# A change to a kernel

A Trainium2 kernel in Tile. Each change is traced through the code before it is run; then its result is given, and at the end why.

## The inputs

From the reference program:

~~~python
kernel_name = 'mk_adaln_ffn_d2_seqx_r4_bd91c2'
~~~

The reference program's inputs, by name, type and shape:

~~~text
x: float32 [128, 64, 1024]
cond_128: float32 [128, 128]
fside_S_0: float32 [64]
L0_cond_W0: float32 [128, 128]
L0_cond_b0: float32 [128]
L0_cond_W1: float32 [128, 128]
L0_cond_b1: float32 [128]
L0_cond_W2: float32 [128, 8]
L0_cond_b2: float32 [8]
L0_cond_weight: float32 [8, 64, 64, 1]
L0_cond_bias_k: float32 [8, 64]
L0_ffn_W_base: float32 [1024, 1024]
L0_ffn_b_base: float32 [1024]
L0_ffn_W_gate: float32 [8, 1024]
L0_ffn_W_thr: float32 [1, 1024]
L0_ffn_b_thr: float32 [1]
L0_ffn_A: float32 [8, 16, 1024]
L0_ffn_B: float32 [8, 1024, 16]
L1_cond_weight: float32 [64, 16, 9]
L1_cond_c_weight: float32 [64, 128]
L1_ffn_gate_w: float32 [8, 1024]
L1_ffn_base_w: float32 [1024, 1024]
L1_ffn_base_b: float32 [1024]
L1_ffn_lora_A: float32 [8, 16, 1024]
L1_ffn_lora_B: float32 [8, 1024, 16]
~~~

## The kernel

This version passes the check below. Parts that the changes do not touch are left out, as marked.

~~~python
# ... lines 1 to 3 stand in the diff
from concourse import mybir
from concourse.masks import make_identity
# ... lines 6 to 11 stand in the diff
AX = mybir.AxisListType
PSUM = bass.MemoryType.PSUM
DRAM = bass.MemoryType.DRAM
P = 128
H = 1024
KC = H // P
KH = KC // 2
NBLK = 64
NSUP = NBLK // 2
E = 8
ER = 128
NG = ER + 10
CUT = {
# ... lines 25 to 27 left out
NR = 292
NCOL = 2 * 290 + 2 * 292
PIECE = 73
@with_exitstack
def two_layers(
    ctx: ExitStack,
    tc: tile.TileContext,
# ... lines 35 to 41 stand in the diff
    lb0: bass.AP,
    toep: bass.AP,
    w1a: bass.AP,
    w1b: bass.AP,
    bias1: bass.AP,
    lb1: bass.AP,
    out: bass.AP,
):
    nc = tc.nc
# ... lines 51 to 56 stand in the diff
    res = ctx.enter_context(tc.tile_pool(name="res", bufs=2))
    ps_m = ctx.enter_context(tc.tile_pool(name="ps_m", bufs=2, space=PSUM))
    ps_c = ctx.enter_context(tc.tile_pool(name="ps_c", bufs=6, space=PSUM))
    def psm(name):
# ... lines 61 to 85 stand in the diff
            (0, P), (P, 2 * P), (2 * P, 3 * P), (3 * P, 3 * P + E), (3 * P + E, 3 * P + E + 64),
            (3 * P + E + 64, 3 * P + E + 65), (3 * P + E + 65, 3 * P + E + 66),
# ... lines 88 to 94 stand in the diff
    nc.gpsimd.iota(iota, pattern=[[1, E]], base=0, channel_multiplier=0, allow_small_or_imprecise_dtypes=True)
    diag = const.tile([P, 8, P], F32, name="diag", tag="toep")
    nc.gpsimd.memset(diag[:, 0:4], 0.0)
    nbthr = const.tile([P, 1], F32, name="nbthr")
    nc.vector.tensor_scalar_mul(nbthr, bthr_sb, -1.0)
    def xtile(name, slot):
        return xin.tile([P, 8 * (P + 1)], F32, name=name, tag=f"x{slot}")
    def load_x(i):
        t = xtile(f"x_{i}", i // 2 % 2)
        nc.sync.dma_start(out=t[:, 0:H], in_=x[i])
        return t[:, 0:H]
    def split(t, raw, c):
        nc.scalar.copy(t[:, 0, c], raw)
        nc.vector.tensor_sub(t[:, 1, c], raw, t[:, 0, c].bitcast(F32))
    class Weights:
        SUMS = {5: (0, 1), 6: (3, 5), 7: (3, 0), 4: (2, 6)}
# ... lines 111 to 160 stand in the diff
            self.w = {
                (g, p): dram.tile([P, 2, KH * CUT[g][0]], F32, name=f"wd{g}{p}") for g in "ab" for p in (4, 5, 6, 7)
            }
            self.queue = []
            self.pair = 3
            self.steps = self.all()
        def slot(self, i, k=1):
            v = self.room[:, i * PIECE : (i + k) * PIECE]
            return v if k == 1 else v.rearrange("p (k c) -> p k c", k=k)
        def later(self, out, in_):
            self.queue.append((out, in_))
        def split(self, s, dst, c0, m):
            i = self.pair
            self.pair = 8 - i
            hi, lo = self.slot(i)[:, 0:m], self.slot(i + 1)[:, 0:m]
            nc.vector.tensor_copy(hi.bitcast(FR), s)
            nc.vector.tensor_sub(lo.bitcast(FR), s, hi)
            self.later(dst[:, :, c0 : c0 + m], self.slot(i, 2)[:, :, 0:m])
        def all(self):
            units = [(W, c) for W in (W1a, W1b) for c in range(0, KH * W.n, PIECE)]
            def load(i, u, q):
                if u < len(units):
                    W, c = units[u]
                    m = min(PIECE, KH * W.n - c)
                    self.later(self.slot(i)[:, 0:m], W.src[:, q, c : c + m])
            for i in range(3):
                load(i, 0, i)
            yield
            yield
            for u, (W, c) in enumerate(units):
                m = min(PIECE, KH * W.n - c)
                s0, s1, s2 = (self.slot(i)[:, 0:m] for i in range(3))
                nc.gpsimd.tensor_sub(s0, s1, s0)
                yield
                self.split(s0, self.w[W.g, 5], c, m)
                nc.gpsimd.tensor_sub(s1, s2, s1)
                nc.gpsimd.tensor_sub(s0, s2, s0)
                load(2, u, 3)
                yield
                self.split(s1, self.w[W.g, 7], c, m)
                load(1, u + 1, 1)
                yield
                self.split(s0, self.w[W.g, 6], c, m)
                nc.gpsimd.tensor_sub(s2, s2, s0)
                load(0, u + 1, 0)
                yield
                self.split(s2, self.w[W.g, 4], c, m)
                load(2, u + 1, 2)
                yield
        def step(self):
            for out_, in_ in self.queue:
# ... lines 212 to 219 stand in the diff
        nc.scalar.dma_start(out=t, in_=src.partition_broadcast(P))
        return t
    order = tc.manual_schedule()
    order.__enter__()
    def spin(name, n):
        t = psc(name)
        for _ in range(n):
            nc.tensor.matmul(t, lhsT=warm[:, 0:P], rhs=warm, start=True, stop=True)
    W0a = Weights(w0a, 0, "a")
# ... lines 229 to 312 stand in the diff
        def __init__(self, name):
            self.name = name
            self.op = {}
# ... lines 316 to 324 stand in the diff
            nc.scalar.copy(h, self.t[p])
            l = half.tile([P, KH, P], FR, name=f"l{p}_{self.name}", tag="l" + p)
            nc.vector.tensor_sub(l, self.t[p], h.bitcast(F32))
            self.op[p] = (h, l)
        def s1(self, eng=nc.gpsimd):
            self.new("S1")
            eng.tensor_add(self.t["S1"], self.t["A21"], self.t["A22"])
        def s2(self):
            self.t["S2"] = t = self.t["A11"]
            nc.vector.tensor_sub(t, self.t["S1"], t)
        def s3(self):
            self.t["S3"] = t = self.t["A21"]
            nc.vector.tensor_sub(t, self.t["A11"], t)
# ... lines 338 to 366 stand in the diff
        wt = w[p]
        for k in range(KH):
            for m, (lhs, rhs) in enumerate(((h, 0), (h, 1), (l, 0))):
                nc.tensor.matmul(
                    ps[:, 0:n], lhsT=lhs[:, k], rhs=wt[:, rhs, k],
                    start=first and k == 0 and m == 0, stop=k == KH - 1 and m == 2,
                    skip_group_check=not first,
                )
    class Nothing:
        def __getattr__(self, name):
            return lambda *_: None
    class Pair:
        def __init__(self, src, layer, Wa, Wb, B, gating):
            self.name = src.name
            self.src = src
            self.W, self.B = {"a": Wa, "b": Wb}, B
            self.gating = gating
            self.bank = {}
            self.r = {}
            self.hw = {}
# ... lines 387 to 392 left out
        def rtile(self, g, what, bufs=1):
# ... lines 394 to 398 left out
        def part(self, g, what):
            n = CUT[g][0]
            nc.vector.tensor_add(self.rtile(g, what), self.bank[g + "Y"][:, 0:n], self.r[g + "p1"][:, 0:n])
# ... lines 402 to 433 left out
        def moe(self, g, b):
            t, d = {"X": (0, 0), "Z": (0, 1), "V": (1, 0), "Y": (1, 1)}[b]
            n, _, off = CUT[g]
# ... lines 437 to 444 left out
        def add_resid(self, eng, dst, g, t, d, other=None):
# ... lines 446 to 453 left out
        def done(self, g, b):
# ... lines 455 to 457 left out
            if b == "X":
                self.rtile(g, "c11", 2)
                dst = self.r[g + "c11"]
                self.add_resid(nc.vector, dst, g, 0, 0, self.bank[g + "X"])
            else:
                dst = src = self.r[g + {"Z": "r1", "V": "r2", "Y": "p1"}[b]]
                if g + b == "bZ":
                    self.rtile(g, "c11", 2)
                    dst = self.r[g + "c11"]
                nc.vector.tensor_add(dst[:, o:m], self.bank[g + b][:, o:m], src[:, o:m])
            self.src.store(t, c0, c1, dst[:, o:m])
    def pieces(v, row, c0, c1):
        _, nrow, width = v.shape
# ... lines 471 to 485 left out
    def gate0(nm, g):
# ... lines 487 to 497 left out
        ad = small.tile([P, E], F32, name=f"ad_{nm}", tag="ad")
        nc.vector.tensor_scalar(ad, ex, er, th, ALU.mult, ALU.subtract)
        nc.vector.tensor_scalar_max(ad, ad, 0.0)
        ws = small.tile([P, 1], F32, name=f"ws_{nm}", tag="ws")
        nc.vector.tensor_reduce(ws, ad, AX.X, ALU.add)
        wz = small.tile([P, 1], F32, name=f"wz_{nm}", tag="wz")
        nc.vector.scalar_tensor_tensor(wz, ws, 0.0, ws, ALU.is_equal, ALU.add)
        nc.vector.reciprocal(wz, wz)
        w = small.tile([P, E], F32, name=f"w_{nm}", tag="wt")
        nc.vector.tensor_scalar(w, ad, wz, 2.0, ALU.mult, ALU.mult)
        return w
    class Source0(Tokens):
        def __init__(self, j):
            super().__init__(f"a{j}")
            self.rows = aggb
            self.j = j
            self.x = {}
            self.ab = {}
        def loads(self, after=None):
# ... lines 517 to 529 stand in the diff
        def block(self, t, n):
            p = (("A11", "A12"), ("A21", "A22"))[t][n]
            self.new(p)
            m = psm(f"mx_{self.name}_{t}_{n}")
            xt = self.x[t]
            dg = diag[:, 2 * (self.j % 2) + t, :]
            for q in range(KH):
                k = KH * n + q
                nc.tensor.matmul(
                    m[:, q * P : (q + 1) * P], lhsT=xt[:, k * P : (k + 1) * P], rhs=dg, start=True, stop=True
                )
            nc.vector.tensor_add(
                self.t[p],
                m.rearrange("p (k c) -> p k c", k=KH),
                self.ab[t].unsqueeze(1).to_broadcast([P, KH, P]),
            )
        def plus(self, t):
            nc.gpsimd.tensor_add(self.x[t], self.x[t], bias0_sb)
# ... lines 548 to 556 left out
    def gate1(nm, g):
# ... lines 558 to 574 left out
        nc.vector.scalar_tensor_tensor(
            o2, iota, ix[:, 1:2], w2.to_broadcast([P, E]), ALU.is_equal, ALU.mult
        )
        w = small.tile([P, E], F32, name=f"w_{nm}", tag="wt")
        nc.vector.tensor_add(w, o1, o2)
        return w
    class Source1(Tokens):
        def __init__(self, j):
            super().__init__(f"b{j}")
            self.rows = ctxb
            self.j = j
            self.x = {}
            self.ab = {}
            self.r = {}
        def loads(self):
            for t in (1, 0):
                i = 2 * self.j + t
                xf = xtile(f"xc_{i}", 0)
                xc = xf.rearrange("p (s t) -> p s t", s=8)
                nc.gpsimd.memset(xc[0:64, :, 0:1], 0.0)
                nc.gpsimd.memset(xc[64:128, :, P : P + 1], 0.0)
                v = x1[i].rearrange("(g c) s t -> s c g t", c=16)
                for s in range(8):
# ... lines 598 to 603 stand in the diff
            for t in (0, 1):
                i = 2 * self.j + t
                r = xtile(f"xr_{i}", 1)
                rv = r[:, 0:H].rearrange("p (s t) -> p s t", s=8)
                nc.sync.dma_start(out=rv[:, 4:8], in_=x1[i][:, 0:4])
                nc.sync.dma_start(out=rv[:, 0:4], in_=x1[i][:, 4:8])
                self.r[t] = r[:, 0:H]
        def residual_plus(self):
            for t in (0, 1):
                nc.gpsimd.tensor_add(self.r[t], self.r[t], bias1_sb)
        def block(self, t, n):
            lo_, hi_ = (("A11", "A12"), ("A21", "A22"))[t]
            if n == 0:
                self.new(lo_)
                self.new(hi_)
            m = psm(f"cv_{self.name}_{t}_{n}")
            xc = self.x[t]
            for g in range(4):
                for j in range(2):
                    nc.tensor.matmul(
                        m[:, g * P : (g + 1) * P],
                        lhsT=xc[:, 4 * n + g, j : j + P],
                        rhs=toep_sb[:, g, j, :],
                        start=j == 0,
                        stop=j == 1,
                    )
            mv = m.rearrange("p (g q o) -> p g q o", g=4, q=8)
            bv = self.ab[t][:, 64 * n : 64 * n + 64].rearrange("p (g o) -> p g o", g=4).unsqueeze(2)
            for q0, p in ((0, lo_), (KH, hi_)):
                nc.vector.tensor_add(
                    self.t[p][:, :, 64 * n : 64 * n + 64].rearrange("p q (g o) -> p g q o", g=4),
                    mv[:, :, q0 : q0 + KH],
                    bv.to_broadcast([P, 4, KH, 16]),
                )
        def resid(self, t, c0, c1):
# ... lines 639 to 656 stand in the diff
        pr.prod("a", 6)
        pr.part("a", "r1")
        at("a6")
        pr.prod("a", 2)
        pr.gate(0)
        pr.src.residual_plus()
        at("a2")
        pr.prod("a", 7)
        pr.part("a", "r2")
        pr.rest("a")
        at("a7")
        pr.prod("a", 5)
        pr.both("a")
        at("a5")
        pr.prod("a", 4)
        pr.turn(0)
        pr.gate(1)
# ... lines 674 to 681 stand in the diff
        pr.prod("b", 4)
        nxt.block(1, 0)
        nxt.block(1, 1)
        nxt.load_ab(0)
        pr.turn(1)
        at("b4")
        pr.prod("b", 1)
        pr.keep("b")
        nxt.s1()
        nxt.parts("A22")
        for b in "VY":
            pr.moe("a", b)
            pr.done("a", b)
        at("b1")
        pr.prod("b", 6)
        pr.part("b", "r1")
        pr.rest("b")
        nxt.block(0, 0)
        nxt.block(0, 1)
        nxt.plus(1)
        at("b6")
        pr.prod("b", 2)
        nxt.parts("A11")
        nxt.s3()
        nxt.s2()
        at("b2")
        pr.prod("b", 7)
        pr.part("b", "r2")
        nxt.parts("S2")
        at("b7")
        pr.prod("b", 5)
        pr.both("b")
        nxt.plus(0)
        nxt.parts("A12")
        for b in "XV":
            pr.moe("b", b)
            pr.done("b", b)
        nxt.s4()
        at("b5")
        pr.prod("b", 3)
        nxt.parts("S3")
        for b in "YZ":
            pr.moe("b", b)
            pr.done("b", b)
# ... lines 726 to 872 stand in the diff
        src = nxt
    order.__exit__(None, None, None)
def _layout(a):
    import numpy as np
    f = {k: np.asarray(v) for k, v in a.items()}
    perm = np.arange(H).reshape(P, 8)[:, [4, 5, 6, 7, 0, 1, 2, 3]].T.reshape(-1)
    major = np.arange(H).reshape(P, 8).T.reshape(-1)
    def weights(base, low, gates, order, rows):
        bt = base.T[:, order]
        head = np.zeros((H, NG), np.float32)
        head[:, 0:ER] = low.reshape(ER, H).T
        n = ER
        for g in gates:
            head[:, n : n + g.shape[0]] = g.T
            n += g.shape[0]
        res = []
        for g in "ab":
            n, halves, _ = CUT[g]
            q = np.zeros((2, 2, P, KH, n), np.float32)
            for d, (o, c0, c1) in enumerate(halves):
                w = np.zeros((H, n), np.float32)
                if o:
# ... lines 895 to 904 stand in the diff
        for n, halves, off in CUT.values():
            for d, (o, c0, c1) in enumerate(halves):
                res[:, off + d * n + o : off + d * n + o + c1 - c0] = bt[:, c0:c1]
        return res
    w0 = weights(
        f["L0_ffn_W_base"], f["L0_ffn_A"], [f["L0_ffn_W_gate"], f["L0_ffn_W_thr"]], perm,
        lambda w: w.reshape(2, KH, P, -1).transpose(0, 2, 1, 3),
    )
    ident = np.arange(H)
    w1 = weights(
        f["L1_ffn_base_w"], f["L1_ffn_lora_A"], [f["L1_ffn_gate_w"]], ident,
        lambda w: w.reshape(P, 2, KH, -1).transpose(1, 0, 2, 3),
    )
    mw = f["L0_cond_weight"][..., 0]
    cw = f["L1_cond_weight"].reshape(4, 16, 16, 9)
    toep = np.zeros((8, 16, 4, 2, 8, 16), np.float32)
    for s in range(8):
        for j in range(2):
            for p in range(8):
                k = 8 * j + s - p
                if 0 <= k <= 8:
                    toep[s, :, :, j, p, :] = cw[:, :, :, k].transpose(2, 0, 1)
    d = {
        "x": f["x"].reshape(NBLK, P, H),
        "chain": np.concatenate(
            [
                f["cond_128"].T, f["L0_cond_W0"], f["L0_cond_W1"], f["L0_cond_W2"], f["L1_cond_c_weight"].T,
                f["L0_cond_b0"].reshape(P, 1), f["L0_cond_b1"].reshape(P, 1),
            ],
# ... lines 934 to 947 stand in the diff
    return {k: np.ascontiguousarray(v) for k, v in d.items()}
def kernel(**inputs):
    import concourse.bacc as bacc
    from concourse.bass_utils import run_bass_kernel_spmd as run
    nc = bacc.Bacc("TRN2", target_bir_lowering=False, num_devices=1)
    arrays, args = {}, []
    for name, a in _layout(inputs).items():
        arrays[f"in_{name}"] = a
        args.append(nc.dram_tensor(f"in_{name}", a.shape, mybir.dt.from_np(a.dtype), kind="ExternalInput").ap())
    args.append(nc.dram_tensor("out_0", (NBLK, P, H), F32, kind="ExternalOutput").ap())
    with tile.TileContext(nc) as tc:
        two_layers(tc, *args)
    r = run(nc, [arrays], core_ids=[0])
    return r.results[0]["out_0"].reshape(P, 64, H)
~~~

## The check

Each version is built for the chip and then run in the instruction-level simulator with its race detector on. The run must end, and the outputs must be finite and agree with the reference within bounds. A version can fail by a data race, a semaphore race, a deadlock, NaN or inf, wrong values, a read of memory that it has not written, or a refusal by the build. The simulator fills memory that was never written with NaN and refuses most reads of bytes that still belong to an earlier tile. Tile gives a tile its slot at its first write; tiles of one tag take their slots in the order in which the code first writes them, while other ready work may be reordered; a deadlock over slots is found when the kernel is built.

## Change 1, to the kernel above

~~~diff
--- before.py
+++ after.py
@@ -1,3 +1,4 @@
+import itertools
 from contextlib import ExitStack
 import concourse.bass as bass
 import concourse.tile as tile
@@ -6,6 +7,7 @@
 from concourse._compat import with_exitstack
 F32 = mybir.dt.float32
 FR = mybir.dt.float32r
+BF = mybir.dt.bfloat16
 U32 = mybir.dt.uint32
 AF = mybir.ActivationFunctionType
 ALU = mybir.AluOpType
@@ -35,7 +37,9 @@
     x: bass.AP,
     chain: bass.AP,
     rows: bass.AP,
-    mixwb: bass.AP,
+    mixi: bass.AP,
+    mixw: bass.AP,
+    mixb: bass.AP,
     w0a: bass.AP,
     w0b: bass.AP,
     bias0: bass.AP,
@@ -51,6 +55,7 @@
     const = ctx.enter_context(tc.tile_pool(name="const", bufs=1))
     dram = ctx.enter_context(tc.tile_pool(name="dram", bufs=1, space=DRAM))
     wa_pool = ctx.enter_context(tc.tile_pool(name="wa", bufs=1))
+    wb_pool = ctx.enter_context(tc.tile_pool(name="wb", bufs=1))
     xin = ctx.enter_context(tc.tile_pool(name="xin", bufs=2))
     half = ctx.enter_context(tc.tile_pool(name="half", bufs=1))
     small = ctx.enter_context(tc.tile_pool(name="small", bufs=2))
@@ -61,25 +66,35 @@
         return ps_m.tile([P, 512], F32, name=name, tag="m")
     def psc(name):
         return ps_c.tile([P, 512], F32, name=name, tag="c")
-    start = tc.tile_pool(name="start", bufs=1)
-    startup = start.__enter__()
-    warm = startup.tile([P, 512], mybir.dt.bfloat16, name="warm")
+    def room(pool, tag):
+        return pool.tile([P, 2, KH * CUT[tag[1]][0]], F32, name=f"room_{tag}_{next(serial)}", tag=tag)
+    serial = itertools.count()
+    warm = res.tile([P, 512], BF, name="warm", tag="c11", bufs=2)
     nc.vector.memset(warm, 0.0)
-    hot = startup.tile([P, 1], F32, name="hot")
+    scratch = const.tile([P, 2 * NCOL], F32, name="scratch", tag="lora")
+    taken = 0
+    def take(n):
+        nonlocal taken
+        taken += n
+        return scratch[:, taken - n : taken]
+    hot = take(1)
     nc.scalar.activation(hot, warm[:, 0:1], AF.Gelu)
-    chain_sb = startup.tile([P, 3 * P + E + 64 + 2], F32, name="chain_sb")
+    chain_sb = take(3 * P + E + 64 + 2)
     nc.sync.dma_start(out=chain_sb, in_=chain)
-    mixwb_sb = startup.tile([P, 64 * 65], F32, name="mixwb_sb")
-    nc.gpsimd.memset(mixwb_sb[:, 0 : 32 * 65], 0.0)
-    nc.vector.memset(mixwb_sb[:, 32 * 65 :], 0.0)
-    for q in range(4):
-        nc.sync.dma_start(out=mixwb_sb[0:E, q * 1040 : (q + 1) * 1040], in_=mixwb[:, q * 1040 : (q + 1) * 1040])
-    attT = startup.tile([P, P], F32, name="attT")
-    nc.vector.memset(attT, 0.0)
-    rows_sb = startup.tile([P, E + 64], F32, name="rows_sb")
+    rows_sb = take(E + 64)
     nc.scalar.dma_start(out=rows_sb, in_=rows[0 : E + 64].partition_broadcast(P))
     bthr_sb = const.tile([P, 1], F32, name="bthr_sb")
     nc.scalar.dma_start(out=bthr_sb, in_=rows[E + 64 :].partition_broadcast(P))
+    mixi_sb = take(E * 64)
+    nc.sync.dma_start(out=mixi_sb, in_=mixi)
+    mix_room = room(wb_pool, "wb2").rearrange("p a c -> p (a c)")[:, 0:2048].rearrange("p (a c) -> p a c", a=4)
+    mixw_sb, agg = mix_room[:, 0:2], mix_room[:, 2:4]
+    nc.gpsimd.memset(mixw_sb, 0.0)
+    mixb_sb = take(64)
+    nc.vector.memset(mixb_sb, 0.0)
+    nc.sync.dma_start(out=mixb_sb[0:E], in_=mixb)
+    attT = take(P)
+    nc.vector.memset(attT, 0.0)
     cond_sb, cW0_sb, cW1_sb, cW2_sb, cwT_sb, cb0_sb, cb1_sb = (
         chain_sb[:, c0:c1]
         for c0, c1 in (
@@ -88,7 +103,6 @@
         )
     )
     cb2_sb, fs_sb = rows_sb[:, 0:E], rows_sb[:, E : E + 64]
-    mixw_sb, mixb_sb = mixwb_sb[:, 0 : 64 * 64], mixwb_sb[:, 64 * 64 :]
     ident = const.tile([P, P], F32, name="ident")
     make_identity(nc, ident)
     iota = const.tile([P, E], F32, name="iota")
@@ -111,50 +125,45 @@
         def __init__(self, src, layer, g):
             self.src, self.layer, self.g = src, layer, g
             self.n = CUT[g][0]
+            self.pool = wa_pool if g == "a" else wb_pool
             self.w = {}
             self.raw = {}
         def __getitem__(self, p):
             return self.w[p]
-        def alloc(self, pool, ps=range(1, 8)):
-            for p in ps:
-                self.w[p] = pool.tile(
-                    [P, 2, KH, self.n], FR, name=f"w{self.layer}{self.g}{p}", tag=f"w{self.g}{p}"
-                )
-        def load(self, ks, room, q0=0):
-            nq = room.shape[2]
-            for i, k in enumerate(ks):
-                nc.sync.dma_start(out=room[:, i], in_=self.src[k][:, q0 : q0 + nq])
-            for q in range(nq):
-                self.raw[(1, 0, 3, 2)[q0 + q], ks] = room[:, :, q]
-        def sum(self, p, ks, room=None, eng=nc.gpsimd):
+        def alloc(self, p):
+            self.w[p] = self.pool.tile(
+                [P, 2, KH, self.n], FR, name=f"w{self.layer}{self.g}{p}", tag=f"w{self.g}{p}"
+            )
+        def view(self, r):
+            return r[:, 0 : KH * self.n].rearrange("p (k c) -> p k c", k=KH)
+        def load(self, p, r, eng=nc.sync):
+            eng.dma_start(out=r[:, 0 : KH * self.n], in_=self.src[:, (1, 0, 3, 2).index(p)])
+            self.raw[p] = self.view(r)
+        def sum(self, p, r=None):
             a, b = self.SUMS[p]
-            if room is None:
-                room = self.raw[a if p == 4 else b, ks]
-            eng.tensor_sub(room, self.raw[a, ks], self.raw[b, ks])
-            self.raw[p, ks] = room
-        def move(self, p, ks, room):
-            nc.scalar.copy(room, self.raw[p, ks])
-            self.raw[p, ks] = room
-        def split(self, p, ks):
-            split(self.w[p], self.raw[p, ks], slice(ks[0], ks[-1] + 1))
+            r = self.raw[a if p in (4, 6) else b] if r is None else self.view(r)
+            nc.gpsimd.tensor_sub(r, self.raw[a], self.raw[b])
+            self.raw[p] = r
+        def split(self, p):
+            self.alloc(p)
+            for k in range(0, KH, 2):
+                split(self.w[p], self.raw[p][:, k : k + 2], slice(k, k + 2))
     class Lora:
         def __init__(self, src, name):
             self.src, self.name = src, name
-        def load(self):
+        def load(self, r, eng=nc.sync):
+            self.raw = r[:, 0:NCOL]
+            eng.dma_start(out=self.raw, in_=self.src)
+        def split(self):
+            self.alloc()
+            split(self.t, self.raw, slice(0, NCOL))
+        def alloc(self):
             self.t = const.tile([P, 2, NCOL], FR, name=self.name, tag="lora")
-            for g in "ab":
-                n, _, off = CUT[g]
-                for d in range(2):
-                    c = slice(off + d * n, off + d * n + n)
-                    r = res.tile([P, NR], F32, name=f"{self.name}{off}_{d}", tag="c11", bufs=2)
-                    nc.sync.dma_start(out=r[:, 0:n], in_=self.src[:, c])
-                    split(self.t, r[:, 0:n], c)
-        def load_at(self, room):
-            self.raw = room
-            nc.sync.dma_start(out=room, in_=self.src)
-        def split(self):
-            self.t = const.tile([P, 2, NCOL], FR, name=self.name, tag="lora")
-            split(self.t, self.raw, slice(0, NCOL))
+        def part(self, i):
+            c = slice(i * NCOL // 4, (i + 1) * NCOL // 4)
+            r = res.tile([P, NR], F32, name=f"{self.name}{i}", tag="c11", bufs=2)[:, 0 : NCOL // 4]
+            nc.sync.dma_start(out=r, in_=self.src[:, c])
+            split(self.t, r, c)
     class Ahead:
         def __init__(self):
             self.room = diag[:, 4:8].rearrange("p k c -> p (k c)")
@@ -212,8 +221,8 @@
                 nc.scalar.dma_start(out=out_, in_=in_)
             self.queue = []
             next(self.steps, None)
-        def fetch(self, W, pool, p):
-            W.alloc(pool, (p,))
+        def fetch(self, W, p):
+            W.alloc(p)
             nc.gpsimd.dma_start(out=W[p], in_=self.w[W.g, p].rearrange("p h (k c) -> p h k c", k=KH))
     def bias_row(src, name):
         t = const.tile([P, H], F32, name=name, tag="bias")
@@ -229,84 +238,110 @@
     W0b = Weights(w0b, 0, "b")
     W1a = Weights(w1a, 1, "a")
     W1b = Weights(w1b, 1, "b")
-    W0a.alloc(wa_pool)
-    K01, K23 = (0, 1), (2, 3)
-    for ks in (K01, K23):
-        W0a.load(ks, startup.tile([P, 2, 4, W0a.n], F32, name=f"st0a{ks[0]}"))
-    xs = {t: load_x(t) for t in (1, 0)}
-    queue = [(p, ks) for p in (1, 2, 3, 6, 7, 5, 4) for ks in (K01, K23)]
-    def fill(n):
-        for _ in range(min(n, len(queue))):
-            W0a.split(*queue.pop(0))
+    B0 = Lora(lb0, "lora0")
+    B1 = Lora(lb1, "lora1")
+    r4, r6, r1, r5, r7 = (room(wb_pool, f"wb{p}") for p in (4, 6, 1, 5, 7))
+    xs = {}
+    W0a.load(1, r4[:, 0])
+    xs[1] = load_x(1)
+    W0a.load(0, r4[:, 1])
+    W0a.load(3, r6[:, 0])
+    xs[0] = load_x(0)
+    W0a.load(2, r6[:, 1])
+    for q in range(2):
+        nc.sync.dma_start(out=mixw_sb[0:E, q], in_=mixw[:, q * 512 : (q + 1) * 512])
+    W0b.load(1, r5[:, 0])
+    W0b.load(0, r5[:, 1])
+    W0b.load(3, r7[:, 0])
+    W0b.load(2, r7[:, 1])
+    bias0_sb = bias_row(bias0, "bias0_sb")
     spin("spin0", 8)
     hid = psm("hid0")
     nc.tensor.matmul(hid[:, 0:P], lhsT=cW0_sb, rhs=cond_sb, start=True, stop=True)
-    h1 = startup.tile([P, P], F32, name="h1")
+    h1 = take(P)
     nc.scalar.activation(h1, hid[:, 0:P], AF.Gelu, bias=cb0_sb)
     spin("spin1", 1)
     hid = psm("hid1")
     nc.tensor.matmul(hid[:, 0:P], lhsT=cW1_sb, rhs=h1, start=True, stop=True)
-    h2 = startup.tile([P, P], F32, name="h2")
+    h2 = take(P)
     nc.scalar.activation(h2, hid[:, 0:P], AF.Gelu, bias=cb1_sb)
     nc.scalar.activation(hot, h2[:, 0:1], AF.Exp)
     spin("spin2", 1)
     lg_ps = psm("lg_ps")
     nc.tensor.matmul(lg_ps[:, 0:E], lhsT=h2, rhs=cW2_sb, start=True, stop=True)
     spin("spin3", 6)
-    lg = startup.tile([P, E], F32, name="lg")
+    sel = take(2 * P).rearrange("p (t b c) -> p t b c", t=2, b=2)
+    nc.vector.tensor_copy(
+        sel, ident[:, 0:4].rearrange("p (t b) -> p t b", t=2).unsqueeze(3).to_broadcast([P, 2, 2, 64])
+    )
+    lg = take(E)
     nc.vector.tensor_add(lg, lg_ps[:, 0:E], cb2_sb)
-    nmx = startup.tile([P, 1], F32, name="nmx0")
+    nmx = take(1)
     nc.vector.tensor_reduce(nmx, lg, AX.X, ALU.max, negate=True)
-    fill(1)
-    att = startup.tile([P, E], F32, name="att")
-    asum = startup.tile([P, 1], F32, name="asum")
+    att, asum = take(E), take(1)
     nc.scalar.activation(att, lg, AF.Exp, bias=nmx, accum_out=asum)
-    arec = startup.tile([P, 1], F32, name="arec")
+    arec = take(1)
     nc.vector.reciprocal(arec, asum)
     nc.vector.tensor_scalar_mul(att, att, arec)
-    fill(1)
+    bc_ps = psm("bc_ps")
+    for t in range(2):
+        nc.tensor.matmul(
+            bc_ps[:, t * E : (t + 1) * E], lhsT=sel[:, t].rearrange("p b c -> p (b c)"), rhs=att,
+            start=True, stop=True,
+        )
     at_ps = psm("at_ps")
     nc.tensor.transpose(at_ps[0:E, 0:P], att, ident)
+    bc = take(2 * E)
+    nc.vector.tensor_copy(bc, bc_ps[:, 0 : 2 * E])
     nc.vector.tensor_copy(attT[0:E], at_ps[0:E, 0:P])
-    spin("spin4", 2)
+    W0a.split(1)
+    def first_mix(t):
+        acc = take(64)
+        m = mixi_sb.rearrange("p (e o) -> p e o", e=E)
+        for e in range(E):
+            s = bc[:, t * E + e : t * E + e + 1]
+            if e == 0:
+                nc.vector.tensor_scalar_mul(acc, m[:, e], s)
+                continue
+            for r0, r1_, dst in (
+                ((0, P, acc),)
+                if e < E - 1
+                else ((0, 64, diag[0:64, t, 0:64]), (64, P, diag[64:P, t, 64:P]))
+            ):
+                nc.vector.scalar_tensor_tensor(
+                    dst, m[r0:r1_, e], s[r0:r1_], acc[r0:r1_], ALU.mult, ALU.add
+                )
+    ab0 = take(2 * P)
     ab_ps = psm("ab_ps")
-    nc.tensor.matmul(ab_ps[:, 0:64], lhsT=attT, rhs=mixb_sb, start=True, stop=True)
-    ab = startup.tile([P, 64], F32, name="ab")
-    nc.vector.tensor_copy(ab, ab_ps[:, 0:64])
+    for b in range(4):
+        nc.tensor.matmul(
+            ab_ps[:, b * 64 : b * 64 + 64], lhsT=attT[:, b : b + 1].to_broadcast([P, P]), rhs=mixb_sb,
+            start=True, stop=True,
+        )
+    nc.tensor.matmul(ab_ps[:, 256:320], lhsT=attT, rhs=mixb_sb, start=True, stop=True)
+    nc.tensor.matmul(ab_ps[:, 320:384], lhsT=cond_sb, rhs=cwT_sb, start=True, stop=True)
+    first_mix(1)
+    nc.vector.tensor_copy(ab0, ab_ps[:, 0:256])
+    first_mix(0)
+    ab, cx = take(64), take(64)
+    nc.vector.tensor_copy(ab, ab_ps[:, 256:320])
+    nc.vector.tensor_add(cx, ab_ps[:, 320:384], fs_sb)
     aggb = dram.tile([NBLK, P], F32, name="aggb")
     nc.scalar.dma_start(out=aggb.rearrange("n (b o) -> (n b) o", b=2), in_=ab)
-    for ks in (K01, K23):
-        W0a.sum(5, ks)
-        W0a.sum(6, ks, startup.tile([P, 2, W0a.n], F32, name=f"ts0a{ks[0]}"))
-    agg = startup.tile([P, 64, 64], F32, name="agg")
-    av = agg.rearrange("b i o -> b (i o)")
-    for q in range(8):
-        mp = psc(f"mp_{q}")
-        nc.tensor.matmul(mp, lhsT=attT, rhs=mixw_sb[:, q * 512 : (q + 1) * 512], start=True, stop=True)
-        if q % 2:
-            nc.vector.tensor_copy(av[:, q * 512 : (q + 1) * 512], mp)
-        else:
-            nc.scalar.copy(av[:, q * 512 : (q + 1) * 512], mp)
-        if q % 2:
-            fill(1)
-    cx_ps = psm("cx_ps")
-    nc.tensor.matmul(cx_ps[:, 0:64], lhsT=cond_sb, rhs=cwT_sb, start=True, stop=True)
-    spin("spin5", 8)
-    cx = startup.tile([P, 64], F32, name="cx")
-    nc.vector.tensor_add(cx, cx_ps[:, 0:64], fs_sb)
     ctxb = dram.tile([NBLK, P], F32, name="ctxb")
-    for t in (1, 0):
-        for b in range(2):
-            nc.sync.dma_start(
-                out=diag[64 * b : 64 * b + 64, t, 64 * b : 64 * b + 64], in_=agg[2 * t + b : 2 * t + b + 1]
-            )
+    nc.scalar.dma_start(out=ctxb.rearrange("n (b o) -> (n b) o", b=2), in_=cx)
+    for p in (5, 6, 7):
+        W0a.sum(p, r1[:, 0] if p == 6 else None)
     aggd = dram.tile([P, 64, 64], F32, name="aggd")
-    nc.sync.dma_start(out=aggd, in_=agg)
-    nc.scalar.dma_start(out=ctxb.rearrange("n (b o) -> (n b) o", b=2), in_=cx)
-    for p in (7, 4):
-        for ks in (K01, K23):
-            W0a.sum(p, ks)
-    fill(4)
+    def mixing(q):
+        mp = psm(f"mp_{q}")
+        nc.tensor.matmul(mp, lhsT=attT, rhs=mixw_sb[:, q % 2], start=True, stop=True)
+        nc.scalar.copy(agg[:, q % 2], mp)
+        nc.sync.dma_start(
+            out=aggd.rearrange("b i o -> b (i o)")[:, q * 512 : (q + 1) * 512], in_=agg[:, q % 2]
+        )
+        if q < 6:
+            nc.sync.dma_start(out=mixw_sb[0:E, q % 2], in_=mixw[:, (q + 2) * 512 : (q + 3) * 512])
     x1 = [dram.tile([P, KC, P], F32, name=f"x1_{i}", tag=f"x1_{i}") for i in range(NBLK)]
     SLOT = {"A21": "ta", "A22": "tb", "A12": "tb", "S1": "tc", "A11": "td"}
     class Tokens:
@@ -316,9 +351,9 @@
             self.t = {}
         def new(self, p):
             self.t[p] = half.tile([P, KH, P], F32, name=f"{p}_{self.name}", tag=SLOT[p])
-        def load_ab(self, t, pool=None):
+        def load_ab(self, t):
             i = 2 * self.j + t
-            self.ab[t] = (pool or res).tile([P, P], F32, name=f"ab{t}_{self.name}", tag=f"ab{t if pool else 0}", bufs=1)
+            self.ab[t] = res.tile([P, P], F32, name=f"ab{t}_{self.name}", tag="ab", bufs=1)
             nc.sync.dma_start(out=self.ab[t], in_=self.rows[i].partition_broadcast(P))
         def parts(self, p):
             h = half.tile([P, KH, P], FR, name=f"h{p}_{self.name}", tag="h" + p)
@@ -338,29 +373,6 @@
         def s4(self):
             self.t["S4"] = t = self.t["A12"]
             nc.vector.tensor_sub(t, t, self.t["S2"])
-        def all(self, fill):
-            self.block(0, 0)
-            self.parts("A11")
-            self.block(1, 0)
-            self.block(1, 1)
-            self.s1(nc.vector)
-            self.parts("A22")
-            self.s3()
-            self.s2()
-            self.parts("S2")
-            self.block(0, 1)
-            fill(1)
-            self.parts("A12")
-            fill(1)
-            self.s4()
-            self.parts("S3")
-            fill(1)
-            self.parts("S1")
-            fill(1)
-            self.parts("S4")
-            fill(10)
-            self.plus(1)
-            self.plus(0)
     LEFT = {1: "A11", 2: "A12", 3: "S4", 4: "A22", 5: "S1", 6: "S2", 7: "S3"}
     def prod(p, ps, tok, w, n, first):
         h, l = tok.op[LEFT[p]]
@@ -517,13 +529,11 @@
             for t in (1, 0):
                 i = 2 * self.j + t
                 self.x[t] = load_x(i)
-            self.mixing()
+            if self.j > 1:
+                self.mixing()
         def mixing(self):
             for t in (1, 0):
                 i = 2 * self.j + t
-                if self.j == 0:
-                    self.load_ab(t, startup)
-                    continue
                 dg = diag[:, 2 * (self.j % 2) + t, :]
                 for b in range(2):
                     nc.sync.dma_start(out=dg[64 * b : 64 * b + 64, 64 * b : 64 * b + 64], in_=aggd[2 * i + b])
@@ -598,6 +608,8 @@
                     o = 1 if s < 4 else 0
                     nc.sync.dma_start(out=xc[16 * s : 16 * s + 16, :, o : o + P], in_=v[s])
                 self.x[t] = xc
+                if t and not self.j:
+                    nc.sync.dma_start(out=toep_sb, in_=toep)
         def plus(self, t):
             pass
         def residual(self):
@@ -639,18 +651,17 @@
             return pieces(self.r[t].rearrange("p (s t) -> p t s", s=8), lambda u: u, c0, c1)
         def store(self, t, c0, c1, src):
             nc.sync.dma_start(out=out[2 * self.j + t][:, c0:c1], in_=src)
-    def run_pair(pr, nxt, steps=None, late=False):
+    def run_pair(pr, nxt, steps=None):
         steps = steps or {}
         def at(place):
             for f in steps.get(place, ()):
                 f()
         def loads():
+            nxt.load_ab(1)
             nxt.loads()
-            nxt.load_ab(1)
         pr.src.residual()
         at("a0")
-        if not late:
-            loads()
+        loads()
         pr.prod("a", 1)
         pr.keep("a")
         at("a1")
@@ -674,8 +685,6 @@
         at("a4")
         pr.prod("a", 3)
         at("a3")
-        if late:
-            loads()
         for b in "XZ":
             pr.moe("a", b)
             pr.done("a", b)
@@ -726,147 +735,101 @@
         nxt.parts("S1")
         nxt.parts("S4")
         at("b3")
-    src = Source0(0)
+    src, second = Source0(0), Source0(1)
     src.x = xs
-    src.mixing()
-    bias0_sb = bias_row(bias0, "bias0_sb")
-    src.all(fill)
-    B0 = Lora(lb0, "lora0")
-    B0.load()
-    start.__exit__(None, None, None)
-    wb_pool = ctx.enter_context(tc.tile_pool(name="wb", bufs=1))
-    K0, K1, K2, K3 = ((k,) for k in range(KH))
-    class Second:
-        def __init__(self, W, slot):
-            self.W, self.slot = W, slot
-        def spare(self, t):
-            r = half.tile([P, KH * P], F32, name=f"st{self.W.layer}{t}{len(self.W.raw)}", tag=t)
-            return r[:, 0 : self.W.n].unsqueeze(1)
-        def load0(self):
-            W = self.W
-            for ks in (K0, K1):
-                t = xtile(f"st{W.layer}{ks[0]}", self.slot)
-                W.load(ks, t[:, 0 : 3 * W.n].rearrange("p (k q c) -> p k q c", k=1, q=3))
-        def load1(self):
-            W = self.W
-            self.own = wb_pool.tile([P, 2, 4, W.n], F32, name=f"st{W.layer}w", tag="wb5")
-            W.load(K23, self.own[:, :, 0:2])
-            W.load(K23, self.own[:, :, 2:3], 3)
-            for ks, t, q in ((K0, "tc", 3), (K1, "td", 3), (K2, "ta", 2), (K3, "tb", 2)):
-                W.load(ks, self.spare(t).unsqueeze(1), q)
-        def sums0(self):
-            W = self.W
-            for i, ks in enumerate((K0, K1)):
-                W.sum(5, ks, self.own[:, i, 3:4])
-                t = res.tile([P, NR], F32, name=f"ws{W.layer}{i}", tag="c11", bufs=2)
-                W.sum(6, ks, t[:, 0 : W.n].unsqueeze(1))
-                W.sum(7, ks)
-        def raws0(self):
-            W = self.W
-            for p in (2, 1, 3):
-                for ks in (K0, K1):
-                    W.split(p, ks)
-            for ks in (K0, K1):
-                W.sum(4, ks, eng=nc.vector)
-        def rest0(self):
-            W = self.W
-            for p in (6, 7, 4):
-                for ks in (K0, K1):
-                    W.split(p, ks)
-            for ks, t in ((K0, "tc"), (K1, "td")):
-                W.move(5, ks, self.spare(t))
-        def raws1(self):
-            W = self.W
-            W.split(1, K23)
-            W.sum(5, K23)
-            W.split(2, K23)
-            for i, ks in enumerate((K2, K3)):
-                W.split(3, ks)
-                for p in (0, 1, 2, 5):
-                    W.raw[p, ks] = W.raw[p, K23][:, i : i + 1]
-                t = res.tile([P, NR], F32, name=f"ws{W.layer}{i + 2}", tag="c11", bufs=2)
-                W.sum(6, ks, t[:, 0 : W.n].unsqueeze(1))
-                W.sum(4, ks)
-                W.sum(7, ks)
-        def rest1(self):
-            W = self.W
-            for ks, t in ((K2, "ta"), (K3, "tb")):
-                W.move(5, ks, self.spare(t))
-            for p in (6, 4, 7):
-                for ks in (K2, K3):
-                    W.split(p, ks)
-            W.alloc(wb_pool, (5,))
-            for ks in (K0, K1, K2, K3):
-                W.split(5, ks)
-    two0 = Second(W0b, 1)
-    two0.load0()
+    src.ab = {t: ab0[:, t * P : (t + 1) * P] for t in range(2)}
+    src.block(1, 0)
+    src.block(1, 1)
+    src.s1(nc.vector)
+    src.block(0, 0)
+    src.parts("A11")
+    mixing(0)
+    mixing(1)
+    src.s3()
+    src.s2()
+    src.parts("S2")
+    W0a.split(6)
+    src.parts("A22")
+    src.block(0, 1)
+    src.parts("A12")
+    W0a.split(2)
+    W0a.sum(4)
+    def step(*fs):
+        return [lambda: [f() for f in fs]]
+    def spare():
+        W = W0b
+        rooms = [half.tile([P, KH * P], F32, name=f"room_{t}", tag=t) for t in ("ta", "tb", "tc", "td")]
+        for k, r in enumerate(rooms):
+            nc.scalar.copy(r[:, 0 : W.n], W.raw[5][:, k])
+        W.raw[5] = rooms
+    def split5():
+        W = W0b
+        W.alloc(5)
+        for k in range(KH):
+            split(W[5], W.raw[5][k][:, 0 : W.n], k)
+    def part(W, p):
+        return lambda: W.split(p)
+    def total(W, p):
+        return lambda: W.sum(p)
+    def left(p):
+        return lambda: src0.parts(p)
+    src0 = src
     steps0 = {
-        "a0": [lambda: W0b.alloc(wb_pool, (1, 2, 3, 4, 6, 7)), two0.load1, two0.sums0],
-        "a1": [two0.raws0],
-        "a6": [two0.rest0],
-        "a2": [two0.raws1],
-        "a7": [two0.rest1],
+        "a1": step(lambda: mixing(2), lambda: mixing(3), left("S3"), part(W0a, 7), part(W0b, 1), total(W0b, 5)),
+        "a6": step(lambda: mixing(4), lambda: mixing(5), left("S1"), part(W0a, 5), part(W0b, 3), total(W0b, 7), total(W0b, 6)),
+        "a2": step(
+            lambda: mixing(6), lambda: mixing(7), part(W0a, 4), part(W0b, 2), total(W0b, 4),
+            lambda: src0.plus(1), lambda: src0.plus(0),
+        ),
+        "a7": step(second.mixing, src0.s4, left("S4"), part(W0a, 3), B0.alloc, lambda: B0.part(0), lambda: B0.part(1)),
+        "a4": step(part(W0b, 4), lambda: B0.part(2), lambda: B0.part(3)),
+        "a3": step(spare, part(W0b, 6), part(W0b, 7), split5),
     }
-    B1 = Lora(lb1, "lora1")
     ahead = Ahead()
-    class Change:
-        def __init__(self):
-            self.raw = {}
-        def load(self, pool, tag, *ws):
-            room = pool.tile([P, 2, KH * CUT[tag[1]][0]], F32, name=f"st_{tag}", tag=tag)
-            for i, (W, p) in enumerate(ws):
-                r = room[:, i, 0 : KH * W.n].rearrange("p (k c) -> p k c", k=KH)
-                nc.sync.dma_start(
-                    out=r, in_=W.src[:, {1: 0, 3: 2, 2: 3}[p]].rearrange("p (k c) -> p k c", k=KH)
-                )
-                self.raw[W.g, p] = r
-        def split(self, W, p):
-            W.alloc(wa_pool if W is W1a else wb_pool, (p,))
-            for k in (0, 2):
-                nc.scalar.copy(W[p][:, 0, k : k + 2], self.raw[W.g, p][:, k : k + 2])
-                nc.vector.tensor_sub(
-                    W[p][:, 1, k : k + 2], self.raw[W.g, p][:, k : k + 2], W[p][:, 0, k : k + 2].bitcast(F32)
-                )
-        def fetch(self, W, p):
-            ahead.fetch(W, wa_pool if W is W1a else wb_pool, p)
-    change = Change()
-    def do(name, *args):
-        return lambda: getattr(change, name)(*args)
-    def load_lora():
-        room = wb_pool.tile([P, 2, KH * NR], F32, name="st_lora1", tag="wb7")
-        B1.load_at(room[:, 0, 0:NCOL])
-    steps_mid = {k: [ahead.step] for k in ("a6", "a2", "a5", "b1", "b6", "b7")}
+    rooms = {}
+    def load(W, p, tag, i=0):
+        def go():
+            if i == 0:
+                rooms[tag] = room(W0a.pool if tag[1] == "a" else W0b.pool, tag)
+            r = rooms[tag][:, i]
+            (B1.load(r, nc.scalar) if W is B1 else W.load(p, r, nc.scalar))
+        return go
+    def fetch(W, p):
+        return lambda: ahead.fetch(W, p)
+    def load_bias():
+        nonlocal bias1_sb
+        bias1_sb = bias_row(bias1, "bias1_sb")
+    bias1_sb = None
+    steps_mid = {k: [ahead.step] for k in ('a6', 'a2', 'a5', 'b4', 'b1', 'b6')}
     steps_last = {
-        "a1": [do("load", wa_pool, "wa1", (W1a, 2), (W1a, 3))],
-        "a2": [do("fetch", W1a, 6)],
-        "a7": [do("split", W1a, 2)],
-        "a5": [do("fetch", W1a, 7)],
-        "a3": [do("fetch", W1a, 5), do("split", W1a, 3)],
-        "b4": [do("load", wb_pool, "wb4", (W1a, 1), (W1b, 1)), do("fetch", W1a, 4)],
-        "b1": [do("split", W1a, 1)],
-        "b6": [do("load", wb_pool, "wb6", (W1b, 2), (W1b, 3))],
-        "b2": [do("split", W1b, 1)],
-        "b7": [do("fetch", W1b, 4)],
-        "b5": [load_lora],
-        "b3": [do("split", W1b, 2)],
+        "a1": step(load(W1a, 2, "wa1")),
+        "a6": step(load(W1a, 3, "wa1", 1)),
+        "a5": step(part(W1a, 2)),
+        "a4": step(fetch(W1a, 6)),
+        "a3": step(fetch(W1a, 7), part(W1a, 3), load_bias),
+        "b4": step(load(W1a, 1, "wb4")),
+        "b6": step(load(W1b, 1, "wb4", 1), part(W1a, 1), fetch(W1a, 5)),
+        "b2": step(fetch(W1a, 4), load(W1b, 2, "wb6")),
+        "b7": step(part(W1b, 1), load(W1b, 3, "wb6", 1)),
+        "b5": step(load(B1, 0, "wb7")),
+        "b3": step(part(W1b, 2)),
     }
     steps1 = {
-        "a1": [do("split", W1b, 3)],
-        "a6": [B1.split, do("fetch", W1b, 6)],
-        "a2": [do("fetch", W1b, 5)],
-        "a5": [do("fetch", W1b, 7)],
+        "a1": step(fetch(W1b, 4), part(W1b, 3)),
+        "a6": step(B1.split),
+        "a7": step(fetch(W1b, 6)),
+        "a4": step(fetch(W1b, 5)),
+        "a3": step(fetch(W1b, 7)),
     }
     for j in range(NSUP):
         last_ = j == NSUP - 1
         if last_:
             toep_sb = const.tile([P, 4, 2, P], F32, name="toep_sb", tag="toep")
-            nc.sync.dma_start(out=toep_sb, in_=toep)
-        nxt = Source1(0) if last_ else Source0(j + 1)
+        nxt = Source1(0) if last_ else Source0(j + 1) if j else second
         run_pair(
-            Pair(src, 0, W0a, W0b, B0, gate0), nxt, steps_last if last_ else steps_mid if j else steps0, j == 0
+            Pair(src, 0, W0a, W0b, B0, gate0), nxt, steps_last if last_ else steps_mid if j else steps0
         )
         src = nxt
-    bias1_sb = bias_row(bias1, "bias1_sb")
     for j in range(NSUP):
         nxt = Source1(j + 1) if j + 1 < NSUP else Nothing()
         run_pair(Pair(src, 1, W1a, W1b, B1, gate1), nxt, None if j else steps1)
@@ -895,10 +858,8 @@
                     w[:, 0:o] = head
                 w[:, o : o + c1 - c0] = bt[:, c0:c1]
                 q[:, d] = rows(w)
-            res.append(q.reshape(4, P, KH, n)[[0, 1, 3, 2]].transpose(2, 1, 0, 3))
+            res.append(q.reshape(4, P, KH * n)[[0, 1, 3, 2]].transpose(1, 0, 2))
         return res
-    def wide(q):
-        return q.transpose(1, 2, 0, 3).reshape(P, 4, -1)
     def lora(b, order):
         bt = b.transpose(0, 2, 1).reshape(ER, H)[:, order]
         res = np.zeros((ER, NCOL), np.float32)
@@ -934,14 +895,16 @@
             axis=1,
         ),
         "rows": np.concatenate([f["L0_cond_b2"], f["fside_S_0"], f["L0_ffn_b_thr"]]),
-        "mixwb": np.concatenate([mw.transpose(0, 2, 1).reshape(E, 64 * 64), f["L0_cond_bias_k"]], axis=1),
+        "mixi": np.concatenate([mw.transpose(2, 0, 1).reshape(64, E * 64)] * 2),
+        "mixw": mw.transpose(0, 2, 1).reshape(E, 64 * 64),
+        "mixb": f["L0_cond_bias_k"],
         "w0a": w0[0],
         "w0b": w0[1],
         "bias0": f["L0_ffn_b_base"],
         "lb0": lora(f["L0_ffn_B"], perm),
         "toep": toep.reshape(P, 4, 2, P),
-        "w1a": wide(w1[0]),
-        "w1b": wide(w1[1]),
+        "w1a": w1[0],
+        "w1b": w1[1],
         "bias1": f["L1_ffn_base_b"][major],
         "lb1": lora(f["L1_ffn_lora_B"], ident),
     }
~~~

### Trace

1. Hunks in order.
   - Arguments: `mixwb` becomes `mixi`, `mixw`, `mixb`.
   - Pools: `wb_pool` opens at the start and the `start` pool goes. `warm` moves to tag `c11`. Startup operands come from `scratch`, tag `lora`.
   - `Weights` gets raw rooms in tags `wb4, wb6, wb1, wb5, wb7`; `mix_room` uses `wb2`. `Lora` loads in quarters.
   - The first mixing matrices come from `first_mix` into `diag`, the others from `mixing(q)` through `aggd`.
   - `load_ab` loses its pool; `all`, `late`, `Second` and `Change` go; step tables `steps0`, `steps_mid`, `steps_last`, `steps1` are rewritten.
   - `toep` and `bias1` loads move. Host layouts change.

2. Does `scratch` hold every `take`? It has 2*1164 = 2328 columns. Running: hot 1, chain 458 → 459, rows 72 → 531, mixi 512 → 1043, mixb 64 → 1107, attT 128 → 1235, h1 and h2 → 1491, sel 256 → 1747, lg 8 → 1755, nmx 1756, att and asum 1765, arec 1766, bc 16 → 1782, ab0 256 → 2038, two `acc` → 2166, ab and cx → 2294. It fits, with 34 spare.

3. When is `scratch` evicted? `B0.alloc` at `a7` takes tag `lora` with one slot. The last reader is `attT` in `mixing(7)`, issued at `a2`; `ab0` was last read by `src.block(0, 1)`. Visible readers all precede it. The first visible `moe` follows `a3`, while B0's quarters end at `a4`: 4*291 = 1164 columns, each 291 wide in a 292 tile.

4. `first_mix` values. `sel[p,t,b,c]` = ident[p, 2t+b], so the matmul gives row m the attention of batch 2t+b. `mixi` is [i, e, o] twice along partitions, matching the old [e, i, o] order. e=0 multiplies, e=1..6 accumulate in `acc`, e=7 writes `diag[0:64, t, 0:64]` and `diag[64:P, t, 64:P]`. These halves start on the same partition as their inputs, and the off-diagonal blocks hold the zeros of `nc.gpsimd.memset(diag[:, 0:4], 0.0)`.

5. `ab0`: lhsT is one column of `attT` broadcast to 128, so every output partition holds the bias row of batch b; columns t*128.. are batches 2t and 2t+1, the layout of `aggb[i]`. `attT` and `mixb_sb` are zeroed over 128 partitions before rows 0:E are filled. Could the six start=True matmuls in one bank damage each other? Per the Trainium skill's PSUM page, `first_mm` clears bits and not data, and each group is a single matmul on its own columns, so earlier results stay.

6. `mixing(q)`: q=0 and 1 run before pair 0, with `mixw_sb` halves loaded; each loads q+2 into its half after its matmul. q=2,3 at `a1`, 4,5 at `a6`, 6,7 at `a2`; `if q < 6` stops the loads at 7. `agg` halves are reused only after the dependency on their DMA. `second.mixing` at `a7` reads `aggd[4..7]` after all eight column writes; its first use is `nxt.block(1, 0)` at `b4`. Because `self.j > 1`, Source0(1) does not read `aggd` early; j=2 calls it normally.

7. W0a raw life. `r4` holds raw 1 and 0, `r6` holds 3 and 2. `W0a.split(1)` precedes sum 5, which overwrites raw 1; sum 6 goes to `r1[:, 0]`; sum 7 overwrites raw 0 after sum 5 read it; sum 4 overwrites raw 2 after `W0a.split(2)`. Raw 3 stays until `a7`. Splits 7, 5, 4, 3 at `a1`, `a6`, `a2`, `a7` precede prods 7, 5, 4, 3.

8. W0b life, in `r5` (1, 0) and `r7` (3, 2). `a1`: split 1, then sum 5. `a6`: split 3, sum 7, then sum 6 over raw 3. `a2`: split 2, sum 4. `a4`: split 4. `a3`: spare copies raw 5, splits 6 and 7, then `split5`.
   Slots: wb1 after `r1` (read by split 6 and sum 4 of W0a); wb2 after mixing(7); wb4 after `r4`; wb6 after `r6`'s raw 3 at `a7`; wb7 after raw 6 and 4 were read; wb5 after raw 7 and the copy. Could `split(7)` wait on its own source? Its source is `r5`, its slot was `r7`, so there is no cycle.

9. Token slots in pair 0. A21 ta, A22 tb, S1 tc, A11 td. `s3` reads A11 before `s2` overwrites it. A12 takes tb after parts A22. S3, S1 and S4 are split at `a1`, `a6`, `a7`, before prods 7, 5, 3. The `spare` rooms take ta to td at `a3`, after `s4` and parts S4, and are read before A21 at `b4`. `plus` at `a2` follows every visible block reader of `x[0]`, `x[1]`; the body of `residual` is left out.

10. Room widths: W0a slices KH*W0a.n out of a `wb` room. The old `Change.load` already put W1a in `wb4` with that width, so CUT a is no wider than b. B1 needs 1164 of KH*292 = 1168 if b is 292; CUT itself is left out, but `NCOL` shows widths 290 and 292. The dead `start` pool takes no space.

11. Last pair. wa1 is loaded after prod 1; W1a splits 2 and 3 at `a5`, `a3`; `part(W1a, 1)` at `b6` then reuses wa1. wb4, wb6, wb7 rooms follow prods b4, b6, b7, and wb4 is free for `fetch(W1b, 4)` after both splits. `fetch(W1b, 7)` at `a3` follows `B1.split` at `a6`. W1b's fetches all come before prod b4. `ahead.step` runs 30*6 = 180 times; the generator has 2 + 32*5 = 162 yields, so the queue drains, and `diag` frees for `toep_sb`. `toep` is loaded in `Source1(0).loads`, before `b4`. `load_bias` at `a3` follows the last `plus` on bias0 in pair 30 and binds `bias1_sb` through `nonlocal`.

12. Host order: [[0,1,3,2]].transpose(1,0,2) gives raw order 1, 0, 3, 2, matching `.index(p)` and Ahead's q. The arguments and dict keys follow the same order. `warm` is last read by spin3, so the two `c11` slots open for B0 quarters.

13. Weighing: no fault found. The riskiest access is `split5` writing wb5 over raw 5's room; `nc.scalar.copy(r[:, 0 : W.n], W.raw[5][:, k])` closes it by moving the data first. The forecast is a pass; the remaining doubt is in the omitted bodies.

Verdict before the run: it passes the check (chance of passing: 79 in 100).

### Result

The version passed the check.

## Why change 1 passed

A near version deadlocked:

~~~text
DeadlockException: Deadlock detected!
Tile A12_a0_327 (needed by I-333, InstTensorTensor from kernel.py::550) is waiting for a slot of tag 'tb' of pool 'half' (bufs=1); all of that tag's slots are held by A22_a0_286.
Tile mp_3_382 (needed by I-383, InstMatmult from kernel.py::338) is waiting for a slot of tag 'm' of pool 'ps_m' (bufs=2); all of that tag's slots are held by mp_2_377, mx_a0_0_1_328.
If the tiles on a line above must be live at the same time, raise bufs= for their tag or give some of them another tag.
  line 919, in kernel: with tile.TileContext(nc) as tc:
~~~

From that version to this one:

~~~diff
--- before.py
+++ after.py
@@ -530,5 +530,6 @@
                 i = 2 * self.j + t
                 self.x[t] = load_x(i)
-            self.mixing()
+            if self.j > 1:
+                self.mixing()
         def mixing(self):
             for t in (1, 0):
@@ -735,5 +736,5 @@
         nxt.parts("S4")
         at("b3")
-    src = Source0(0)
+    src, second = Source0(0), Source0(1)
     src.x = xs
     src.ab = {t: ab0[:, t * P : (t + 1) * P] for t in range(2)}
@@ -749,4 +750,5 @@
     src.parts("S2")
     W0a.split(6)
+    src.parts("A22")
     src.block(0, 1)
     src.parts("A12")
@@ -777,8 +779,8 @@
         "a6": step(lambda: mixing(4), lambda: mixing(5), left("S1"), part(W0a, 5), part(W0b, 3), total(W0b, 7), total(W0b, 6)),
         "a2": step(
-            lambda: mixing(6), lambda: mixing(7), left("A22"), part(W0a, 4), part(W0b, 2), total(W0b, 4),
+            lambda: mixing(6), lambda: mixing(7), part(W0a, 4), part(W0b, 2), total(W0b, 4),
             lambda: src0.plus(1), lambda: src0.plus(0),
         ),
-        "a7": step(src0.s4, left("S4"), part(W0a, 3), B0.alloc, lambda: B0.part(0), lambda: B0.part(1)),
+        "a7": step(second.mixing, src0.s4, left("S4"), part(W0a, 3), B0.alloc, lambda: B0.part(0), lambda: B0.part(1)),
         "a4": step(part(W0b, 4), lambda: B0.part(2), lambda: B0.part(3)),
         "a3": step(spare, part(W0b, 6), part(W0b, 7), split5),
@@ -824,5 +826,5 @@
         if last_:
             toep_sb = const.tile([P, 4, 2, P], F32, name="toep_sb", tag="toep")
-        nxt = Source1(0) if last_ else Source0(j + 1)
+        nxt = Source1(0) if last_ else Source0(j + 1) if j else second
         run_pair(
             Pair(src, 0, W0a, W0b, B0, gate0), nxt, steps_last if last_ else steps_mid if j else steps0
~~~

The weak place is slot `tb`: `SLOT` gives A22 and A12 the same tag, and the `half` pool has one buffer. A12's first write is the `nc.vector.tensor_add` in `src.block(0, 1)`, so every reader of A22 must be able to finish before it. The near version had A22's last readers, `left("A22")`, in the `"a2"` entry of `steps0`, long after `block(0, 1)`.

Its message shows the result. A12_a0_327 waits for `tb`, held by A22_a0_286. The blocked add cannot read mx_a0_0_1_328, so that PSUM tile keeps one of the two `m` slots; mp_2_377 holds the other, and mp_3_382 waits. Likely the order under `tc.manual_schedule()` closes the cycle: the `nc.vector.tensor_sub` of A22's parts stands behind the waiting add on the same engine. The message does not name that instruction.

Here `src.parts("A22")` stands before `src.block(0, 1)`, and the `"a2"` entry no longer has `left("A22")`. A22 is split into its `h` and `l` tiles first, `tb` is freed, A12 is written, and the `m` bank drains.

The deciding rule comes from the code (one tag, one buffer) and the message: a tile's slot needs its predecessor's readers to be reachable before the new tile's first write.

On a chip. No chip run of this version is shown, and a pass in the simulator leaves that open.

The trace in hindsight. The forecast was right. Step 9 decided the point at issue with "A12 takes tb after parts A22", though it did not follow the two-slot `m` tag that the waiting add would have held. The counts recompute: 2294 of 2328 scratch columns, 291 per quarter, 162 yields against 180 steps. The pass settles the order of `tb` and of the `wb` rooms for the build. Steps 3, 9 and 10 rested in part on left-out bodies: `moe`, `residual` and `CUT`.

To carry over. When a split of a tile is moved into a later step, check that no tile sharing its single-buffer tag is first written before that step, and which PSUM slots the blocked write would keep held.
